# A change to a kernel

A Trainium2 kernel in Tile. Each change is traced through the code before it is run; then its result is given, and at the end why.

## The inputs

From the reference program:

~~~python
kernel_name = 'mk_pixart_seq_d1_seqx_r4_5fe24f'
~~~

The reference program's inputs, by name, type and shape:

~~~text
x: float32 [16, 256, 256]
cond_1024: float32 [16, 256]
ctx_1024: float32 [16, 256, 256]
L0_xcond_W_mod: float32 [256, 1536]
L0_xcond_b_mod: float32 [1536]
L0_xcond_W_qkv: float32 [256, 768]
L0_xcond_b_qkv: float32 [768]
L0_xcond_W_proj: float32 [256, 256]
L0_xcond_b_proj: float32 [256]
L0_xcond_W_qc: float32 [256, 256]
L0_xcond_b_qc: float32 [256]
L0_xcond_W_kvc: float32 [256, 512]
L0_xcond_b_kvc: float32 [512]
L0_xcond_W_cproj: float32 [256, 256]
L0_xcond_b_cproj: float32 [256]
L0_xcond_W_mlp1: float32 [256, 1024]
L0_xcond_b_mlp1: float32 [1024]
L0_xcond_W_mlp2: float32 [1024, 256]
L0_xcond_b_mlp2: float32 [256]
~~~

## The kernel

This version passes the check below. Parts that the changes do not touch are left out, as marked.

~~~python
from collections import defaultdict
from itertools import chain
from contextlib import ExitStack
import concourse.bass as bass
import concourse.tile as tile
from concourse import mybir
from concourse.masks import make_identity
from concourse._compat import with_exitstack
F32 = mybir.dt.float32
F32R = mybir.dt.float32r
AF = mybir.ActivationFunctionType
ALU = mybir.AluOpType
AX = mybir.AxisListType
P = 128
EPS = 1e-6
@with_exitstack
def pixart_block(
    ctx: ExitStack,
    tc: tile.TileContext,
    x, cond, ctxt,
    W_mod, b_mod, W_qkv, W_proj, b_proj, W_qc, W_kvc,
    W_cproj, b_cproj, W_mlp1, W_mlp2, b_mlp2, bias_rows,
    out,
):
    nc = tc.nc
    B, N, H = x.shape
    NH = 16
    HD = H // NH
    SCALE = HD ** -0.5
    NT = N // P
    KC = H // P
    MLP = W_mlp1.shape[1]
    NF = MLP // P
    class InOrder:
        def __init__(self, eng, on):
            self.eng, self.on = eng, on
        def __getattr__(self, op):
            f = getattr(self.eng, op)
            def issue(*a, **k):
                i = f(*a, **k)
                return tc.keep_in_program_order(i) if self.on else i
            return issue
    E_ = {'CUT': 8, 'LN': {'s': 'pool', 'c': 'pool', 'q': 'pool'}, 'ON': (1, 1, 1), 'L0': -16, 'L1': 1, 'S0': -7, 'A0': 0, 'T0': 1, 'S1': 5, 'A1': 7, 'L2': 9, 'T1': 9, 'S2': 32, 'AP': 23, 'DV': (0, 1), 'HP': (1, 0), 'BZ': {}, 'AV': {1: [(1, 2), (1, 3)], 9: [(0, 0), (0, 1)]}, 'AHEAD': (0, 0, 0, 0, 0, 2), 'TW': {(21, 6): 'cb', (23, 5): 'u0', (23, 7): 'u1', (25, 2): 'u2', (27, 3): 'u3', (27, 7): 'h2a', (28, 0): 'l2 h0p u5', (28, 2): 'h1p', (28, 4): 'h3p', (28, 7): 'u4 u6', (29, 0): 'l3d', (29, 1): 'l0', (29, 2): 'l1', (29, 7): 'h5p', (30, 1): 'u7 h6d h7p', (30, 3): 'h4p', (31, 1): 'l4 l6d', (31, 2): 'l5d x2', (31, 4): 'l7', (31, 7): 'b2'}, 'BE': 'G0 av P g0 A1 G1 G2 N1 F7 g1 S0 PF s2 G3 aT aL p2 a2 G4 x3 b3 S1 S2 T2 C r0 G5 S3 G6 S4 s3 CF x4 F8 g2 G7 S5 F9 p3 S6 G8 a3 r1 G9 F10 G10 T3 g3 b4 S7 s4 F11 S8 S9 F12 G11 p4 a4 F13 r2 S10 G12 x5', 'XP': 1, 'IL': 1, 'MF': 0, 'SH': 4, 'RAMP': 1, 'HA': 1, 'MP': 16, 'W': (7, 1, 0, 0), 'PRE': 'load z0kp silu b12 turn brow L0a z0qp L0b b4 L0d T0t hik scale lok sc1 lg L1a b5 T0h L1b T0l ld2 one0 shift b3 K0a bk hiq lc L1d lp L2a K0m loq K0h T1t K0y0p T1h K0l K0x0 bq hiv K0l0 T1l z1qp K0x1 K0l1 Q0a Q0m K1a K0y1p lov Q0h Q0l Q0x1 K1b Q0l0 bv z1kp V0a Q0l1 Q0x0 Q1a Q1b L2b Q1y0 K1x0 V0b K1l b9 Q0y0p Q0y1p Q1l', 'SL': {(-1, 0): 'L2c ld3 K1l0 K1y1', (-1, 1): 'Q1l0 T2t Q1y1 V1a T2h Q1x0 K1l1 K1x1 T2p', (-1, 2): 'wm V1b Q1x1 z2kp vone', (-1, 3): 'ga K1y0', (-1, 4): 'pb M0 Q1l1 ld4 gs L3a', (-1, 5): 'L3b L3p one1', (-1, 6): 'one2 K2a L3c K2m', (-1, 7): 'z2qp mods cb', (0, 0): 'gm lx sp0', (0, 2): 'sp1 sc2', (0, 3): 'sp3', (0, 6): 'sp2', (1, 4): 'sp4'}}
    PE = InOrder(nc.tensor, True)
    ACT, DVE, POOL, SP = (InOrder(e, True) for e in (nc.scalar, nc.vector, nc.gpsimd, nc.sync))
    const = ctx.enter_context(tc.tile_pool(name="const", bufs=1))
    work = ctx.enter_context(tc.tile_pool(name="work", bufs=2))
    dram = ctx.enter_context(tc.tile_pool(name="dram", bufs=2, space=bass.MemoryType.DRAM))
    psum = ctx.enter_context(tc.tile_pool(name="psum", bufs=2, space=bass.MemoryType.PSUM))
    LONG, SHORT = "gen", "tr"
    ps_turn = [0]
    def ps_gen(name, tag=None):
        if tag is None and ps_turn[0] is not None:
            ps_turn[0] ^= 1
            tag = (SHORT, LONG)[ps_turn[0]]
        tag = tag or SHORT
        return psum.tile([P, 512], F32, tag=tag, name=name, bufs=2)
    wz = const.tile([P, P], F32, name="wz")
    DVE.memset(wz, 0.0)
    ident = const.tile([P, P], F32, name="ident")
    make_identity(nc, ident)
    mhalf = const.tile([P, 2], F32, name="mhalf")
    POOL.memset(mhalf, -0.5)
    big = [const.tile([P, 2, 8, N], F32R, name=f"big{i}") for i in range(3)]
    vts = [const.tile([P, NT, NH, 32], F32, name=f"v{i}") for i in range(3)]
    mxs = [const.tile([P, 160], F32, name=f"mx{i}") for i in range(3)]
    for t_ in mxs:
        POOL.memset(t_, 0.0)
    wself = const.tile([P, 16, H], F32R, name="wself")
    ones = const.tile([8, N], F32, name="ones")
    DVE.memset(ones, 1.0)
    BMOD, BQKV, BQC, BKVC, BM1 = 0, 12, 18, 20, 24
    ct_ = work.tile([B, 2, H], F32, tag="qkh", name="c_sb", bufs=3)
    c_sb, th = ct_[:, 0], ct_[:, 1]
    SP.dma_start(c_sb, cond)
    X = {}
    def tok(ap, b):
        return ap[b].rearrange("(t p) h -> p t h", p=P)
    def load_x(b):
        X[b] = work.tile([P, NT, H], F32, tag="x", name=f"x_{b}", bufs=5)
        SP.dma_start(X[b], tok(x, b))
    brow = const.tile([32, P], F32, name="brow")
    def stage(w_ap, c0, name, tag="pt", bufs=5, t=None, q=SP):
        if t is None:
            t = work.tile([P, KC, H], F32, tag=tag, name=name, bufs=bufs)
        q.dma_start(t, w_ap[:, c0:c0 + H].rearrange("(k p) c -> p k c", p=P))
        return t
    def split(hi, lo, src, eng=POOL, hp=0):
        (DVE, POOL, ACT)[E_['HP'][hp]].tensor_copy(hi, src) if E_['HP'][hp] < 2 else ACT.copy(hi, src)
        eng.tensor_tensor(lo, src, hi, ALU.subtract)
    def wtile(name, c):
        return [const.tile([P, KC, c], F32R, name=f"{name}{s}") for s in ("h", "l")]
# ... lines 93 to 95 left out
    cpT = const.tile([P, 12, B], F32, name="cpT")
    bqkv = const.tile([P, 6, B], F32, name="bqkv")
    sc1 = const.tile([P, 2, 2, B], F32, name="sc1")
    bT = const.tile([P, 32], F32, name="bT")
    sT = const.tile([P, KC, B], F32, name="sT")
    cb = const.tile([P, H], F32, name="cb")
    gd = dram.tile([B, 4, H], F32, name="gd", bufs=1)
    cd = dram.tile([1, H], F32, name="cd", bufs=1)
    st = psum.tile([P, 2, 512], F32, tag="st", name="st", bufs=1)
    sp = [psum.tile([P, 512], F32, tag=f"s{r}", name=f"s{r}", bufs=1) for r in range(2)]
# ... lines 106 to 119 left out
    def busy(n, where):
        for _ in range(n):
            PE.matmul(where[:, :P], wz, wz, start=True, stop=True)
    ts = [work.tile([P, 2, KC, H], F32, tag="pt", name=f"wf{i}", bufs=5) for i in range(3)]
    wm0, wm1, wk, wq, wv = (ts[i // 2][:, i % 2] for i in range(5))
    dummy = const.tile([P, 2], F32, name="dummy")
    def f_load():
        X[0] = work.tile([P, NT, H], F32, tag="x", name="x_0", bufs=5)
        ACT.dma_start(X[0], tok(x, 0))
        stage(W_mod, H, "", t=wm1)
        SP.dma_start(brow, bias_rows)
        stage(W_qkv, H, "", t=wk)
        stage(W_mod, 0, "", t=wm0)
        stage(W_qkv, 0, "", t=wq)
        load_x(1)
        stage(W_qkv, 2 * H, "", t=wv)
    def f_silu():
        ACT.activation(dummy, mhalf, AF.Tanh)
        ACT.activation(th, c_sb, AF.Tanh, scale=0.5)
        DVE.scalar_tensor_tensor(th, th, 1.0, c_sb, ALU.add, ALU.mult)
    def f_turn():
        pst = st[:, 1, 480:]
        for k in range(KC):
            PE.transpose(pst[:, k * B:(k + 1) * B], th[:, k * P:(k + 1) * P], ident[:B, :B])
        ACT.mul(sT.rearrange("p k b -> p (k b)"), pst[:, :KC * B], 0.5)
    def f_brow():
        pst = sp[1][:, :32]
        PE.transpose(pst[:, :32], brow, ident[:32, :32])
        ACT.copy(bT, pst[:, :32])
    def f_scale():
        cols(cpT[:, 2:4], [wm1], sT, bT[:, BMOD + 2:BMOD + 4], "scale")
    def f_sc1():
        DVE.tensor_scalar(sc1[:, 0], cpT[:, 2:4], 1.0, None, ALU.add)
    def f_shift():
        cols(cpT[:, 0:2], [wm0], sT, bT[:, BMOD:BMOD + 2], "shift")
    def f_b(i):
        w = (wq, wk, wv)[i]
        cols(bqkv[:, 2 * i:2 * i + 2], [w], cpT, bT[:, BQKV + 2 * i:BQKV + 2 * i + 2], "b" + "qkv"[i])
    def f_hi(i):
        ACT.copy((Wq, Wk, Wv)[i][0], (wq, wk, wv)[i])
    def f_lo(i):
        w = (Wq, Wk, Wv)[i]
        (POOL if i < 2 else DVE).tensor_tensor(w[1], (wq, wk, wv)[i], w[0], ALU.subtract)
    gA = []
    def f_loads_g():
        gb = work.tile([B, 2, 2, H], F32, tag="pt", name="gb", bufs=5)
        gA.extend([gb[:, 0], gb[:, 1], stage(W_mod, 2 * H, "wga", "g", 3)])
        SP.dma_start(gA[1][:, 0], b_mod[2 * H:3 * H].partition_broadcast(B))
    def f_loads_p():
        gA.append(stage(W_proj, 0, "wp_f", "g", 3))
        SP.dma_start(gA[1][:, 1], b_proj.partition_broadcast(B))
    cB = []
    def f_loads_c():
        cB.extend([const.tile([1, H], F32, name="bc"), stage(W_cproj, 0, "wcp_f", "x1", 7)])
        SP.dma_start(cB[0], b_cproj.partition_broadcast(1))
    def f_ga():
        pst = ps_gen("ps_ga")
        for k in range(KC):
            PE.matmul(pst[:B, :H], sT[:, k], gA[2][:, k], start=(k == 0), stop=(k == KC - 1))
        DVE.tensor_tensor(gA[0][:, 0], pst[:B, :H], gA[1][:, 0], ALU.add)
    def f_pb():
        pst = ps_gen("ps_pb")
        for k in range(KC):
            PE.matmul(pst[:B, :H], bqkv[:, 4 + k], gA[3][:, k], start=(k == 0), stop=(k == KC - 1))
        DVE.tensor_tensor(gA[0][:, 1], pst[:B, :H], gA[1][:, 1], ALU.add)
    def f_gs():
        POOL.tensor_tensor(gA[0][:, 1], gA[0][:, 1], gA[0][:, 0], ALU.mult)
        SP.dma_start(gd[:, 0:2], gA[0])
    def f_cb():
        pst = ps_gen("ps_cb")
        for k in range(KC):
            PE.matmul(pst[:1, :H], bT[:, BKVC + 2 + k:BKVC + 3 + k], cB[1][:, k],
                      start=(k == 0), stop=(k == KC - 1))
        DVE.tensor_tensor(cB[0], pst[:1, :H], cB[0], ALU.add)
        SP.dma_start(cd, cB[0])
    def f_loads_x():
        cB.extend([stage(W_kvc, 0, "wkc_f", "g", 3), stage(W_qc, 0, "wqc_f", "c", 2),
                   stage(W_kvc, H, "wvc_f", "x1", 7)])
    def f_split(i):
        w = (Wp, Wkc, Wqc, Wvc, Wcp)[i]
        split(w[0], w[1], (gA, cB, cB, cB, cB)[i][(3, 2, 3, 4, 1)[i]])
    wm = []
    def f_wm():
        wm.extend(stage(W_mod, c * H, f"wmod{c}", "x1", 7) for c in (3, 4))
        gm.append(stage(W_mod, 5 * H, "wmod5", "x1", 7))
        gm.append(work.tile([B, 2, H], F32, tag="x1", name="gB", bufs=7))
        SP.dma_start(gm[1][:, 0], b_mod[5 * H:6 * H].partition_broadcast(B))
        SP.dma_start(gm[1][:, 1], b_mlp2.partition_broadcast(B))
    gm = []
    def f_gm():
        w, gB = gm
        pst = ps_gen("ps_gm")
        for k in range(KC):
            PE.matmul(pst[:B, :H], sT[:, k], w[:, k], start=(k == 0), stop=(k == KC - 1))
        DVE.tensor_tensor(gB[:, 0], pst[:B, :H], gB[:, 0], ALU.add)
        POOL.tensor_tensor(gB[:, 1], gB[:, 1], gB[:, 0], ALU.mult)
        SP.dma_start(gd[:, 2:4], gB)
    def f_mods():
        cols(cpT[:, 6:10], wm, sT, bT[:, BMOD + 6:BMOD + 10], "mods", ps_gen("ps_mods"))
    def f_sc2():
        DVE.tensor_scalar(sc1[:, 1], cpT[:, 8:10], 1.0, None, ALU.add)
    class Box:
        pass
    def layernorm(src, name):
        o = Box()
        def stats():
            o.st = work.tile([P, NT, 6], F32, tag="bnst", name=f"st_{name}")
            for t in range(NT):
                DVE.bn_stats(o.st[:, t], src()[:, t])
        def rstd(power=True):
            o.mv = work.tile([P, NT, 2], F32, tag="bnmv", name=f"mv_{name}")
            for t in range(NT):
                DVE.bn_aggr(o.mv[:, t], o.st[:, t])
            o.rs = work.tile([P, NT], F32, tag="rstd", name=f"rs_{name}")
            if power:
                o.pow()
        def pow():
            POOL.tensor_scalar(o.rs, o.mv[:, :, 1], EPS, None, ALU.add)
            POOL.tensor_tensor(o.rs, o.rs, mhalf, ALU.pow)
        def apply(eng=E_['LN'].get(name[0])):
            o.xn = work.tile([P, NT, H], F32, tag="xn", name=f"xn_{name}", bufs=3)
            for t in range(NT):
                if eng == "act":
                    ACT.activation(o.xn[:, t], src()[:, t], AF.Identity, bias=o.nb[:, t:t + 1],
                                   scale=o.rs[:, t:t + 1])
                else:
                    (DVE if eng == "dve" else POOL).tensor_scalar(
                        o.xn[:, t], src()[:, t], o.mv[:, t, 0:1], o.rs[:, t:t + 1],
                        ALU.subtract, ALU.mult)
        def shift():
            o.nb = work.tile([P, NT], F32, tag="nb", name=f"nb_{name}")
            POOL.tensor_scalar(o.nb, o.mv[:, :, 0], -1.0, None, ALU.mult)
            POOL.tensor_tensor(o.nb, o.nb, o.rs, ALU.mult)
        o.steps, o.pow, o.shift = [stats, rstd, apply], pow, shift
        return o
    def whole(pieces, o):
        for i, p in enumerate(pieces):
            PE.transpose(o.ps[:, i * P:(i + 1) * P], p, ident)
    HALF = 0.53
    def after(name):
        gate = PE.nop()
        tc.add_manual_dep(gate.ins, name, mybir.DependencyInfo(
            mybir.DependencyClass.Sync, mybir.DependencyReason.DATA), reason="one bank, two halves of the array")
    def half_turns(pieces, o):
        done = []
        def half(h):
            rows = slice(64 * h, 64 * h + 64)
            for i, p in enumerate(pieces):
                if i == 0 and done:
                    after(done[0])
                ins = PE.transpose(o.ps[:, i * P + 64 * h:i * P + 64 * h + 64], p[rows], ident[rows, rows])
                if i == len(pieces) - 1:
                    done.append(ins.ins.name)
                yield HALF
        return half(0), half(1)
    def transposed(src, name, scale=None, pool=False, bias=None):
        o = Box()
        def pieces():
            o.ps = ps_gen(f"psT_{name}", SHORT)
            return [src()[:, t, f * P:(f + 1) * P] for f in range(KC) for t in range(NT)]
        def turn():
            whole(pieces(), o)
        def halves():
            return half_turns(pieces(), o)
        def evac():
            y = o.y = work.tile([P, KC, N], F32, tag="y", name=f"y_{name}", bufs=2)
            if scale is None:
                ACT.copy(y.rearrange("p k n -> p (k n)"), o.ps)
            else:
                for f in range(KC):
                    ACT.activation(y[:, f], o.ps[:, f * N:(f + 1) * N], AF.Identity, scale=scale[f],
                                   bias=bias[f] if bias else 0.0)
        def cut():
            hi = work.tile([P, KC, N], F32R, tag="xTh", name=f"xTh_{name}", bufs=5)
            lo = work.tile([P, KC, N], F32R, tag="xTl", name=f"xTl_{name}", bufs=5)
            o.xT = (hi, lo)
            POOL.tensor_copy(hi, o.y)
            POOL.tensor_tensor(lo, o.y, hi, ALU.subtract)
        def high():
            hi = work.tile([P, KC, N], F32R, tag="xTh", name=f"xTh_{name}", bufs=5)
            lo = work.tile([P, KC, N], F32R, tag="xTl", name=f"xTl_{name}", bufs=5)
            o.xT = (hi, lo)
            if scale is None:
                ACT.copy(hi.rearrange("p k n -> p (k n)"), o.ps)
            else:
                for f in range(KC):
                    ACT.activation(hi[:, f], o.ps[:, f * N:(f + 1) * N], AF.Identity, scale=scale[f])
        def low():
            hi, lo = o.xT
            if scale is None:
                DVE.tensor_tensor(lo.rearrange("p k n -> p (k n)"), o.ps,
                                  hi.rearrange("p k n -> p (k n)"), ALU.subtract)
            else:
                for f in range(KC):
                    DVE.scalar_tensor_tensor(lo[:, f], o.ps[:, f * N:(f + 1) * N], scale[f],
                                             hi[:, f], ALU.mult, ALU.subtract)
        def low_pool():
            hi, lo = o.xT
            y = work.tile([P, KC, N], F32, tag="y", name=f"y_{name}", bufs=2)
            if scale is None:
                ACT.copy(y.rearrange("p k n -> p (k n)"), o.ps)
            else:
                for f in range(KC):
                    ACT.activation(y[:, f], o.ps[:, f * N:(f + 1) * N], AF.Identity, scale=scale[f])
            POOL.tensor_tensor(lo, y, hi, ALU.subtract)
        o.parts = [turn, high, low]
        o.low_pool, o.low_dve = low_pool, low
        o.turn, o.high, o.low = turn, high, low_pool if pool else low
        o.halves, o.evac, o.cut = halves, evac, cut
        return o
    def mm3(dst, W, f, xT):
        n = 0
        for k in range(KC):
            for a, b in ((W[0], xT[0]), (W[0], xT[1]), (W[1], xT[0])):
                PE.matmul(dst, a[:, k, f * P:(f + 1) * P], b[:, k],
                          start=(n == 0), stop=(n == 3 * KC - 1))
                n += 1
    def mm3_tok(dst, xT, t, W, kn=KC, start=True, stop=True):
        n = 0
        for k in range(kn):
            for a, b in ((xT[0], W[0]), (xT[0], W[1]), (xT[1], W[0])):
                PE.matmul(dst, a[:, k, t * P:(t + 1) * P], b[:, k],
                          start=(start and n == 0), stop=(stop and n == 3 * kn - 1))
                n += 1
    def lane(o, half):
        rows = slice(half * 64, half * 64 + 64)
# ... lines 346 to 363 left out
    def lane0(x):
        if x:
            x.ps, x.fresh = ps_gen(f"ps_{x.name}", LONG), True
        return lane(x, 0) if x else iter(())
    def lane1(y):
        return lane(y, 1) if y else iter(())
    def take(it, n):
        for _ in range(n):
            yield next(it, 1)
    def beside(a, b):
        ab, at = [chain(*a), chain(*b)], [0, 0]
        while min(at) < 1e9:
            i = at[1] < at[0]
            at[i] += next(ab[i], 1e9)
    def to_stack(W, src, bias, dst, which, name):
# ... lines 379 to 381 left out
        def first():
            o.ps = ps_gen(f"ps_{name}", LONG)
            mm3(o.ps[:, 0:N], W, 0, src.xT)
        def third():
            mm3(o.ps[:, N:], W, 1, src.xT)
        def second():
            third()
            high()
        def high():
            o.hi = work.tile([P, KC, N], F32R, tag="qkh", name=f"h_{name}", bufs=3)
            for f in range(KC):
                ACT.activation(o.hi[:, f], o.ps[:, f * N:(f + 1) * N], AF.Identity, bias=bias[f])
        def low():
            o.lo = work.tile([P, KC, N], F32R, tag="qkl", name=f"l_{name}", bufs=3)
            for f in range(KC):
                DVE.scalar_tensor_tensor(o.lo[:, f], o.ps[:, f * N:(f + 1) * N], bias[f], o.hi[:, f],
                                         ALU.add, ALU.subtract)
        def low_pool():
            o.lo = work.tile([P, KC, N], F32R, tag="qkl", name=f"l_{name}", bufs=3)
            y = work.tile([P, KC, N], F32, tag="A", name=f"y_{name}", bufs=1)
            for f in range(KC):
                ACT.activation(y[:, f], o.ps[:, f * N:(f + 1) * N], AF.Identity, bias=bias[f])
            POOL.tensor_tensor(o.lo, y, o.hi, ALU.subtract)
        def send(f, part, q=SP):
            row = f * 64 + ((0, 3 - lo_row)[part] if part < 2 else lo_row)
            q.dma_start(dst[row:row + 4 * HD - 3:4].bitcast(F32), (o.hi if part < 2 else o.lo)[:, f].bitcast(F32))
        def send_all():
            for part in range(3):
                for f in range(KC):
                    send(f, part)
# ... lines 412 to 414 left out
        o.low_pool = low_pool
        o.high, o.low = high, low
        o.send_high = lambda: [send(f, part) for part in range(2) for f in range(KC)]
        o.send_low = lambda: [send(f, 2) for f in range(KC)]
        o.steps = [first, second, lambda: (low(), send_all())]
        return o
    def to_v(W, src, vt, name):
        o = Box()
        o.W, o.src, o.tok, o.name = W, src, True, f"v_{name}"
        def first():
            o.ps = ps_gen(f"psv_{name}", SHORT)
            mm3_tok(o.ps[:, 0:H], src.xT, 0, W)
        def second():
            mm3_tok(o.ps[:, H:], src.xT, 1, W)
            keep()
        def keep():
            ACT.copy(vt[:, :, :, 0:HD], o.ps.rearrange("p (t h i) -> p t h i", t=NT, h=NH))
        o.steps = [first, second]
        o.keep = keep
        return o
    X1 = {}
    G = {}
    X2d = dram.tile([B, N, H], F32, name="x2d", bufs=1)
    def load(u):
        if u.kind == "s":
            load_x(u.b)
        elif u.kind == "m":
            mlp_load(u.b)
        else:
            u.ct = work.tile([P, NT, H], F32, tag="c", name=f"c_{u.b}")
            SP.dma_start(u.ct, tok(ctxt, u.b))
    def bc_t(ap):
        return ap.unsqueeze(1).to_broadcast([P, NT, H])
    def build_pre(u):
        b = u.b
        u.mx = mxs[u.n % 3]
        if u.kind == "s":
            ln = layernorm(lambda: X[b], f"s{b}")
            u.ln = [ln]
            T = transposed(lambda: ln.xn, f"s{b}", [sc1[:, 0, f, b:b + 1] for f in range(KC)])
# ... lines 455 to 458 left out
        else:
            lc = layernorm(lambda: u.ct, f"c{b}")
            lx = layernorm(lambda: X1[b], f"q{b}")
            u.ln = [lc, lx]
            Tc = transposed(lambda: lc.xn, f"c{b}", pool=True)
            Tx = transposed(lambda: lx.xn, f"q{b}", pool=True)
            u.T = [Tc, Tx]
            u.K = to_stack(Wkc, Tc, [bT[:, BKVC + f:BKVC + f + 1] for f in range(KC)], u.k, 1, f"kc{b}")
            u.Q = to_stack(Wqc, Tx, [bT[:, BQC + f:BQC + f + 1] for f in range(KC)], u.q, 0, f"qc{b}")
            u.V = to_v(Wvc, Tc, u.v, f"c{b}")
    def build_post(u):
        b, name = u.b, f"{u.kind}{u.b}"
        W = Wp if u.kind == "s" else Wcp
        o = Box()
        def begin():
            if u.kind == "c":
                return
            G[b] = work.tile([P, 2, H], F32, tag="g", name=f"g_{b}", bufs=3)
            SP.dma_start(G[b].rearrange("p a h -> p (a h)"),
                         gd[b, 0:2].rearrange("a h -> (a h)").partition_broadcast(P))
        def gate():
            if u.kind == "c":
                return
            o.xg = work.tile([P, NT, H], F32, tag="x1", name=f"xg_{b}", bufs=7)
            POOL.tensor_tensor(o.xg, X[b], bc_t(G[b][:, 1]), ALU.add)
        def pieces(hf):
            o.ps = ps_gen(f"psA{hf}_{name}", SHORT)
            return [u.oT[hf][:, r, t * P:(t + 1) * P] for t in range(NT) for r in range(2)]
        def turn(hf):
            whole(pieces(hf), o)
        def halves(hf):
            return half_turns(pieces(hf), o)
        def norm(hf):
            if hf == 0:
                o.A = work.tile([P, NT, H], F32, tag="A", name=f"A_{name}", bufs=1)
            pv = o.ps.rearrange("p (x h c) -> p x h c", x=4, h=4)
            rc = work.tile([P, 4, 4, 1], F32, tag="rc", name=f"rc{hf}_{name}")
            DVE.reciprocal(rc, pv[:, :, :, HD:HD + 1])
            A = o.A.rearrange("p t (r f) -> p (t r) f", r=2)[:, :, 64 * hf:64 * hf + 64]
            DVE.tensor_tensor(A.rearrange("p x (h i) -> p x h i", h=4),
                              pv[:, :, :, 0:HD], rc.to_broadcast([P, 4, 4, HD]), ALU.mult)
        aT = transposed(lambda: o.A, f"a{name}", pool=True)
        def proj(half):
            if half == 0:
                o.ps = ps_gen(f"psP_{name}")
            for t in range(NT):
                for k in range(KC):
                    for a, b in (((1, 0),) if half else ((0, 0), (0, 1))):
                        PE.matmul(o.ps[:, t * H:(t + 1) * H], aT.xT[a][:, k, t * P:(t + 1) * P], W[b][:, k],
                                  start=(half == t == k == b == 0), stop=(half == 1 and t == NT - 1 and k == KC - 1),
                                  skip_group_check=True)
        def end():
            t1 = work.tile([P, NT, H], F32, tag="t1", name=f"t1_{name}")
            o.t1 = t1
            ACT.copy(t1.rearrange("p t h -> p (t h)"), o.ps)
        def add():
            t1 = o.t1
            if u.kind == "s":
                POOL.tensor_tensor(t1, t1, bc_t(G[b][:, 0]), ALU.mult)
                X1[b] = o.xg
                POOL.tensor_tensor(X1[b], o.xg, t1, ALU.add)
            else:
                POOL.tensor_tensor(t1, t1, X1[b], ALU.add)
                o.out = t1
        def store():
            if u.kind == "c":
                SP.dma_start(tok(X2d, b), o.out)
        def finish():
            o.out = work.tile([P, NT, H], F32, tag="t1", name=f"t1_{name}")
            DVE.tensor_tensor(o.out.rearrange("p t h -> p (t h)"), o.ps,
                              X1[b].rearrange("p t h -> p (t h)"), ALU.add)
            store()
        o.finish = finish
        o.W, o.src, o.tok, o.name = W, aT, True, f"P_{name}"
        o.aT, o.begin, o.gate, o.turn, o.norm, o.proj, o.end, o.add, o.store = aT, begin, gate, turn, norm, proj, end, add, store
        u.post, o.halves, o.n = o, halves, u.n
    def heads(g):
        return [(par, 2 * g + j) for j in range(2) for par in range(2)]
    turn_of_s = [0]
    def side(home, r):
        return home[r] if isinstance(home, (list, tuple)) else home[:, r]
    def s_tile(u, g, par, t, bank=None, home=sp):
# ... lines 541 to 545 left out
        for j in range(2):
            PE.matmul(side(home, bank)[:, j * N:(j + 1) * N],
                      u.q[par * 64:par * 64 + 63, 2 * g + j, t * P:(t + 1) * P],
                      u.k[par * 64:par * 64 + 63, 2 * g + j, :], start=True, stop=True)
            if j == 0:
                yield 1
        mx = u.mx[:, 128 * (g // 2):128 * (g // 2) + 16].rearrange("p (r a t) -> p r a t", r=2, a=4)
        a = slice(2 * (g % 2), 2 * (g % 2) + 2)
        if alone or apart:
            DVE.tensor_reduce(mx[:, par, a, t], side(home, bank).rearrange("p (j n) -> p j n", j=2),
# ... lines 556 to 559 left out
        yield 1
    def m_part(u, hf):
        u.pm = ps_gen(f"psm_{u.n}_{hf}", SHORT)
        PE.transpose(u.pm[:, :P], u.mx[:, 32 * hf:32 * hf + P], ident)
        m_send(u, hf)
    def m_halves(u, hf):
        o = Box()
        o.ps = u.pm = ps_gen(f"psm_{u.n}_{hf}", SHORT)
        return half_turns([u.mx[:, 32 * hf:32 * hf + P]], o)
    def m_send(u, hf):
        m = work.tile([P, P], F32R, tag="m", name=f"m_{u.n}_{hf}", bufs=1)
        at = 96 * hf
        ACT.mul(m[at:at + 16], u.pm[at:at + 16, :P], -1.0)
        SP.dma_start(u.q[63:128:64, 4 * hf:4 * hf + 4, :].bitcast(F32), m[at:at + 16].bitcast(F32))
    def t_part(u, pair, par, st):
        for c in range(NT):
            PE.matmul(side(st, par)[:, c * N:(c + 1) * N],
                      u.k[par * 64:par * 64 + 64, pair, c * P:(c + 1) * P],
                      u.q[par * 64:par * 64 + 64, pair, :], start=True, stop=True)
            if c == 0:
                yield 1
        yield 1
    def exp(u, pair, st):
        u.pt[pair] = work.tile([P, 2, NT, N], F32, tag="pt", name=f"pt_{u.n}_{pair}", bufs=5)
        if isinstance(st, list):
            for r in range(2):
                ACT.activation(u.pt[pair][:, r].rearrange("p c n -> p (c n)"), st[r], AF.Exp, scale=SCALE)
            return
        ACT.activation(u.pt[pair].rearrange("p r c n -> p (r c n)"), st.rearrange("p r n -> p (r n)"),
                       AF.Exp, scale=SCALE)
    later = []
    def exps():
        for f in later:
            f()
        later.clear()
    def in_turn(*pieces):
        for _ in range(2):
            for f in pieces:
                next(f)
    def av_part(u, g):
        if g % 2 == 0:
            u.po = ps_gen(f"o_{u.n}_{g}", SHORT).rearrange("p (g n) -> p g n", g=2)
        for c in range(NT):
            for h in range(4):
                par, pair = g % 2, g // 2 * 4 + h
                PE.matmul(u.po[h * 32:(h + 1) * 32, g % 2], u.v[:, c, par * 8 + pair], u.pt[pair][:, par, c],
                          start=(c == 0), stop=(c == NT - 1), tile_position=(0, h * 32))
        if g % 2 == 1:
            oT = work.tile([P, 2, N], F32, tag="oT", name=f"oT_{u.n}_{g}")
            last = u.n == nu - 1 and g == 3
            (DVE.tensor_copy if last else ACT.copy)(oT.rearrange("p g n -> p (g n)"),
                                                    u.po.rearrange("p g n -> p (g n)"))
            u.oT.append(oT)
# ... lines 613 to 623 left out
        u.oT, u.pt = [], {}
        units.append(u)
    nu = len(units)
    M = {}
    def mlp_load(b):
        m = M[b] = M.get(b) or Box()
        if not hasattr(m, "h"):
            m.h, m.hT, m.kept = {}, {}, []
        m.xt = work.tile([P, NT, H], F32, tag="x" if b > 1 else "c", name=f"x2_{b}", bufs=5 if b > 1 else 2)
        SP.dma_start(m.xt, tok(X2d, b))
        m.ln = layernorm(lambda: m.xt, f"m{b}")
    def mlp_bias(b):
        POOL.tensor_tensor(M[b].xt, M[b].xt, bc_t(cb), ALU.add)
    def mlp_stats(b, power=False):
        M[b].ln.steps[0]()
        M[b].ln.steps[1](power)
    def mlp_apply(b):
        M[b].ln.steps[2]("dve")
    def mlp_gates(b):
        m = M[b]
        m.g = work.tile([P, 2, H], F32, tag="g", name=f"gm_{b}", bufs=3)
        SP.dma_start(m.g.rearrange("p a h -> p (a h)"),
                     gd[b, 2:4].rearrange("a h -> (a h)").partition_broadcast(P))
    def mlp_residual(b):
        m = M[b]
        m.xg = work.tile([P, NT, H], F32, tag="x1", name=f"xmg_{b}", bufs=7)
        DVE.tensor_tensor(m.xg, m.xt, bc_t(m.g[:, 1]), ALU.add)
    def mlp_T(b):
# ... lines 652 to 657 left out
        y = work.tile([P, KC, N], F32, tag="y", name=f"xTf_m{b}", bufs=2)
# ... lines 659 to 670 left out
    TURN = 6
    def mlp_turn(b):
        m = M[b]
        m.z = work.tile([P, 4, KC, NT * 32], F32, tag="xn", name=f"z_{b}", bufs=3)
        m.y = work.tile([P, 4, KC, NT * 32], F32, tag="y", name=f"yT_{b}", bufs=2)
        for t in range(NT):
            DVE.transpose(m.z[:, :, :, 32 * t:32 * t + 32].rearrange("p j k c -> p k j c"),
                          m.ln.xn[:, t].rearrange("p (k c j) -> p k j c", k=KC, j=4))
        for a in range(4):
            SP.dma_start(m.y[:, a].rearrange("p k c -> p (k c)"),
                         m.z[32 * a:32 * a + 32].rearrange("r j k c -> r j (k c)"))
    def mlp_turned(b):
        m = M[b]
        hi, lo = m.xT = (Wkc, Wqc)[b % 2]
        for f in range(KC):
            DVE.tensor_scalar(m.z[:, :, f], m.y[:, :, f], sc1[:, 1, f, b:b + 1],
                              cpT[:, 6 + f, b:b + 1], ALU.mult, ALU.add)
        y = m.z.rearrange("p a k c -> p k a c")
        hi, lo = [w.rearrange("p k (a c) -> p k a c", a=4) for w in (hi, lo)]
        DVE.tensor_copy(hi, y)
        DVE.tensor_tensor(lo, y, hi, ALU.subtract)
    NCH = NF // 2
    def mlp_first(b, c):
        ph = ps_gen(f"ph_{b}_{c}", LONG).rearrange("p (j n) -> p j n", j=2)
        for j in range(2):
            mm3(ph[:, j], W1, 2 * c + j, M[b].xT)
        M[b].h[c] = ph
# ... lines 698 to 700 left out
        def keep():
            kept = park() if callable(park) else park
            for j in range(2):
                f = BM1 + 2 * c + j
                ACT.activation(kept[:, j], o.ps[:, j * N:(j + 1) * N], AF.Identity, bias=bT[:, f:f + 1])
            M[b].h[c] = kept
            M[b].kept.append(c)
        o.high = o.keep = keep
        o.low = o.send_high = o.send_low = lambda: None
        return o
    def ahead_of_mlp(n, b):
        u = Box()
        u.n, u.kind, u.b = n, "m", b
        m = M[b] = M.get(b) or Box()
        if not hasattr(m, "h"):
            m.h, m.hT, m.kept = {}, {}, []
        return u
    def mlp_gelu(b, c):
# ... lines 719 to 722 left out
        hf, hh, hl = [work.tile([P, 2, N], t, tag=tag, name=f"{n}_{b}_{c}", bufs=bufs)
# ... lines 724 to 737 left out
    def mlp_second(b, c):
# ... lines 739 to 743 left out
        if done:
            t1 = work.tile([P, NT, H], F32, tag="t1", name=f"mt_{b}")
            y = work.tile([P, NT, H], F32, tag="x1", name=f"y_{b}", bufs=7)
# ... lines 747 to 764 left out
    def tail_word(w):
# ... lines 766 to 772 left out
        if c == "u":
            if j < 4:
                wf[j] = stage(W_mlp1, j * H, f"w1_{j}", "x")
            else:
                wf[j] = work.tile([P, 2, H], F32, tag="x", name=f"w2_{j}", bufs=5)
# ... lines 778 to 787 left out
    at = defaultdict(list)
    u0, u1 = units[:2]
    def one_rows(i):
        for par in range(2):
            SP.dma_start(big[i][par * 64 + 63:par * 64 + 64, 1].bitcast(F32), ones)
    u2 = units[2]
    word = {}
# ... lines 795 to 805 left out
    for n, v in (("0", u0), ("1", u1), ("2", u2)):
        word["T" + n + "t"], word["T" + n + "h"], word["T" + n + "l"] = v.T[0].parts
        word["T" + n + "p"] = v.T[0].low_pool
        for c in "KQ":
            o = getattr(v, c)
            word[c + n + "l"] = o.parts[2]
            word[c + n + "m"], word[c + n + "h"] = o.third, o.high
            word[c + n + "p"] = o.low_pool
            for f in range(KC):
                for q, k in enumerate("xyl"):
                    word[f"{c}{n}{k}{f}"] = lambda o=o, q=q, f=f: o.send(f, q)
                    word[f"{c}{n}{k}{f}p"] = lambda o=o, q=q, f=f: o.send(f, q, POOL)
            word[c + n + "s"] = lambda o=o: [o.send(f, q) for f in range(KC) for q in range(3)]
    for n in range(2):
# ... lines 820 to 825 left out
    for n in range(3):
        for h, c in enumerate("qk"):
            for e, q in (("", DVE), ("p", POOL)):
                word[f"z{n}{c}{e}"] = lambda n=n, h=h, q=q: q.memset(big[n][:, h].bitcast(F32), 0.0)
    for n in range(40):
        word[f"b{n}"] = lambda n=n: busy(n, sp[0])
        word[f"d{n}"] = lambda n=n: busy(n, ps_gen("ps_warm", SHORT))
        word[f"c{n}"] = lambda n=n: busy(n, st[:, 1])
    for n in (2, 3, 4):
        word[f"ld{n}"] = lambda n=n: load(units[n])
    u3 = units[3]
    for k, f in zip("abpc", (u3.ln[0].steps[0], lambda: u3.ln[0].steps[1](False), u3.ln[0].pow, u3.ln[0].steps[2])):
        word["L3" + k] = f
    word["M0"] = lambda: m_part(u0, 0)
    for i in range(5):
        word[f"sp{i}"] = lambda i=i: f_split(i)
    word["vone"] = lambda: [POOL.memset(v[:, :, :, HD:], 1.0) for v in vts]
    for n, f in (("load", f_load), ("silu", f_silu), ("turn", f_turn), ("brow", f_brow),
                 ("scale", f_scale), ("sc1", f_sc1), ("shift", f_shift),
                 ("lg", f_loads_g), ("lp", f_loads_p), ("lc", f_loads_c), ("lx", f_loads_x),
                 ("ga", f_ga), ("pb", f_pb), ("gs", f_gs), ("cb", f_cb),
                 ("wm", f_wm), ("mods", f_mods), ("sc2", f_sc2), ("gm", f_gm)):
        word[n] = f
# ... lines 849 to 853 left out
    for p, ws in E_['SL'].items():
        at[p] += [word[w] for w in ws.split()]
    ACT.on, POOL.on, SP.on = E_['ON']
    tail = []
    for i in range(3):
        b = i if i < 2 else 0
        u = ahead_of_mlp(nu + i, b)
        u.T, u.ln = [], []
# ... lines 862 to 867 left out
        def park(i, c):
            tag = places[i][c]
            if isinstance(tag, tuple):
                return lambda: work.tile([P, 2, N], F32, tag=tag[0], name=f"hk_{i}_{c}", bufs=tag[1])
            return tag if tag is None else vts[2].rearrange("p t (a h) i -> p t a (h i)", a=2)[:, tag]
        u.K = to_hidden(b, 0 if i < 2 else 3, M[b].src, park(i, 0))
        if i < 2:
            u.Q, u.V = to_hidden(b, 1, M[b].src, park(i, 1)), to_hidden(b, 2, M[b].src, park(i, 2))
        tail.append(u)
    def unit(n):
        return units[n] if 0 <= n < nu else None
    def later_unit(n):
        return tail[n - nu] if nu <= n < nu + len(tail) else unit(n)
    def visit(n, k, home=sp):
        v, e = unit(n + 1), k
        s = t = none
        if v:
            s = [s_tile(v, e // 2, par, e % 2, par, home) for par in range(2)]
        if n >= 0:
            bank = sp if n == nu - 1 and k % 2 else st
            t = [t_part(units[n], k, par, bank) for par in range(2)]
            later.append(lambda: exp(units[n], k, bank))
        return s, t
    none = (), ()
    PLAN = [
        ("kh", "s t m1", "m1 t s", "m1s kH E o1 add gate kl"),
        ("c1", "s t Q12", "t P2 s P10", "L1 ld kL E"),
        ("", "s t T pe A1 V3", "s t Q4 T A1 Q1", "hadd E L2 Te Tc c2"),
        ("", "s t V9", "Q1 t s Q6", "E n1"),
        ("qh store", "s t", "s t qH", "E L3 o0 ql qL"),
        ("", "t s a E m0 K6", "t s V4 a m0 V2", "ae ac m0s e5 lc s1"),
        ("", "s t K1 A0 K5 U E", "V2 t s V4 U A0", "begin e6 Vk Ue s6"),
        ("", "s t P12", "K2 t s K1 K9", "E n0 Uc s7 e7"),
    ]
    lanes = {}
    def beat(n, k):
        if n < 0:
            s, t = visit(n, k, (st, sp)[k % 2])
            beside([s[0]], [s[1]])
            return
        cur, prev, nxt = unit(n), unit(n - 1), unit(n + 1)
        q2, q3, q4 = (v if v and v.n >= m else None
                      for v, m in zip(map(later_unit, (n + 2, n + 3, n + 4)), (1, 2, 3)))
        p1, p2, p3 = (v and v.post for v in map(unit, (n - 1, n - 2, n - 3)))
        whole_p = prev and prev.n == nu - 2
        if p2 and p2.n > nu - 3:
            p2 = None
        if p3 and p3.n > nu - 4:
            p3 = None
        lc = q4 if q4 and q4.kind == "c" else None
        ls = q4 if q4 and q4.kind in ("s", "m") and q4.ln else None
        lx = q3 if q3 and q3.kind == "c" else None
        late = lx and lx.b in (0, B - 2, B - 1)
        early = lc if lc and lc.b not in (0, B - 2, B - 1) else None
        c5 = unit(n + 5)
        ln = lambda v, i: lambda *a: v.ln[i].steps
        def attention(v, hf):
            if v:
                av_part(v, 2 * hf)
                av_part(v, 2 * hf + 1)
        on = lambda v, f: f if v else lambda: None
        T1 = lx and (lx.T[1],)
        do = {
            "E": exps, "o1": lambda: attention(prev, 1), "o0": lambda: attention(cur, 0),
            "kh": on(q2, lambda: q2.K.high()), "kl": on(q2, lambda: q2.K.low()),
            "kH": on(q2, lambda: q2.K.send_high()), "kL": on(q2, lambda: q2.K.send_low()),
            "qh": on(q2 and hasattr(q2, "Q"), lambda: q2.Q.high()), "ql": on(q2 and hasattr(q2, "Q"), lambda: q2.Q.low()),
            "qH": on(q2 and hasattr(q2, "Q"), lambda: q2.Q.send_high()), "qL": on(q2 and hasattr(q2, "Q"), lambda: q2.Q.send_low()),
            "Vk": on(q2 and hasattr(q2, "V"), lambda: q2.V.keep()),
            "m1s": lambda: m_send(cur, 1), "m0s": on(nxt, lambda: m_send(nxt, 0)),
            "Te": on(q3 and q3.T, lambda: q3.T[0].evac()), "Tc": on(q3 and q3.T, lambda: q3.T[0].cut()),
            "Ue": on(lx, lambda: lx.T[1].evac()), "Uc": on(lx, lambda: lx.T[1].cut()),
            "ae": on(p1, lambda: p1.aT.evac()), "ac": on(p1, lambda: p1.aT.cut()),
            "n1": on(p1, lambda: p1.norm(1)), "n0": lambda: cur.post.norm(0),
            "pe": on(p2, lambda: p2.end()), "hadd": on(p2 and (p2.n == nu - 3), lambda: (p2.add(), p2.store())),
            "add": on(p3, lambda: p3.add()), "gate": on(p1, lambda: p1.gate()),
            "store": on(p3, lambda: p3.store()), "begin": lambda: cur.post.begin(),
            "ld": on(ls and n > 0, lambda: load(ls)),
            "lc": on(c5 and c5.kind == "c", lambda: load(c5)),
            "c1": on(lc, lambda: lc.ln[0].steps[0]()),
            "c2": on(lc or ls and ls.kind == "m", lambda: [f() for f in lc.ln[0].steps[1:]] if lc else mlp_bias(ls.b)),
            "s1": on(ls, lambda: ls.ln[0].steps[0]()),
            "s6": on(ls, lambda: ls.ln[0].steps[1]()),
            "s7": on(ls, lambda: ls.ln[0].steps[2]()),
            "e5": on(early, lambda: early.ln[1].steps[0]()),
            "e6": on(early, lambda: early.ln[1].steps[1]()),
            "e7": on(early, lambda: early.ln[1].steps[2]()),
            "L1": on(late, lambda: lx.ln[1].steps[0]()), "L2": on(late, lambda: (lx.ln[1].steps[1](), lx.ln[1].shift())),
            "L3": on(late, lambda: lx.ln[1].steps[2]("act")),
        }
        turn = {
            "m1": lambda: m_halves(cur, 1), "m0": on(nxt, lambda: m_halves(nxt, 0)),
            "T": on(q3 and q3.T, lambda: q3.T[0].halves()),
            "U": on(lx, lambda: lx.T[1].halves()),
            "A1": on(p1, lambda: p1.halves(1)), "A0": lambda: cur.post.halves(0),
            "a": on(p1, lambda: p1.aT.halves()),
        }
        on_x = {"Q": (q2, "Q"), "V": (q2, "V"), "K": (q3, "K"), "P": (None if whole_p else p1, None)}
        on_y = {"Q": (q2, "Q"), "V": (q2, "V"), "K": (q3, "K"), "P": (p2, None)}
        def piece(word, i, visits, made):
# ... lines 968 to 981 left out
            else:
                if word not in made:
                    made[word] = turn[word]() or none
                yield from made[word][i]
        before, x, y, then = PLAN[k]
# ... lines 987 to 996 left out
    for n in range(-1, nu):
        ACT.on = E_['ON'][0] or n >= nu - 1
        for k in range(8):
            beat(n, k)
            for f in at[n, k]:
                f()
            for w in E_['TW'].get((n, k), "").split():
                tail_word(w)
    last, o, q = units[-1], units[-1].post, units[-2].post
    chunks = [(b, c) for b in range(B) for c in range(NCH)]
    M[0].h[3] = tail[2].K.ps.rearrange("p (j n) -> p j n", j=2)
    for b in range(2):
        M[b].xT = M[b].src.xT
    done = {
        "av": lambda: (av_part(last, 2), av_part(last, 3)), "P": lambda: (q.proj(0), q.proj(1)), "PF": q.finish,
        "A1": lambda: o.turn(1), "N1": lambda: o.norm(1), "aT": o.aT.turn, "aL": lambda: (o.aT.high(), o.aT.low_dve()),
        "C": lambda: (o.proj(0), o.proj(1)), "CF": o.finish,
    }
    ACT.on = True
    for w in E_['BE'].split():
        done[w]() if w in done else tail_word(w)
    for i, (b, c) in list(enumerate(chunks))[12:]:
        ACT.on = i < E_['AP']
# ... lines 1020 to 1054 left out
_P = 'L0_xcond_'
_INS = ['x', 'cond_1024', 'ctx_1024'] + [_P + n for n in (
    'W_mod', 'b_mod', 'W_qkv', 'W_proj', 'b_proj', 'W_qc', 'W_kvc',
    'W_cproj', 'b_cproj', 'W_mlp1', 'W_mlp2', 'b_mlp2')] + ['bias_rows']
_OUTS = [((16, 256, 256), 'float32')]
def _layout(inputs):
    import numpy as _np
    def heads_inner(a):
        s = a.shape
        return a.reshape(s[:-1] + (s[-1] // 128, 8, 16)).swapaxes(-1, -2).reshape(s)
# ... lines 1065 to 1072 left out
def kernel(**inputs):
# ... lines 1074 to 1080 left out
    for name, a in _layout(inputs).items():
        arrays[f"in_{name}_dram"] = a
        args.append(nc.dram_tensor(f"in_{name}_dram", a.shape, _mybir.dt.from_np(a.dtype), kind="ExternalInput").ap())
    for i, (shape, dtype) in enumerate(_OUTS):
        dt = _mybir.dt.from_np(_np.dtype(dtype))
        args.append(nc.dram_tensor(f"out_{i}_dram", shape, dt, kind="ExternalOutput").ap())
# ... lines 1087 to 1091 left out
~~~

## The check

Each version is built for the chip and then run in the instruction-level simulator with its race detector on. The run must end, and the outputs must be finite and agree with the reference within bounds. A version can fail by a data race, a semaphore race, a deadlock, NaN or inf, wrong values, a read of memory that it has not written, or a refusal by the build. The simulator fills memory that was never written with NaN and refuses most reads of bytes that still belong to an earlier tile. Tile gives a tile its slot at its first write; tiles of one tag take their slots in the order in which the code first writes them, while other ready work may be reordered; a deadlock over slots is found when the kernel is built.

## Change 1, to the kernel above

~~~diff
--- before.py
+++ after.py
@@ -428,7 +428,7 @@
             mm3_tok(o.ps[:, H:], src.xT, 1, W)
             keep()
         def keep():
-            ACT.copy(vt[:, :, :, 0:HD], o.ps.rearrange("p (t h i) -> p t h i", t=NT, h=NH))
+            ACT.copy(vt[:, :, :, 0:32:2], o.ps.rearrange("p (t h i) -> p t h i", t=NT, h=NH))
         o.steps = [first, second]
         o.keep = keep
         return o
@@ -481,23 +481,26 @@
                 return
             o.xg = work.tile([P, NT, H], F32, tag="x1", name=f"xg_{b}", bufs=7)
             POOL.tensor_tensor(o.xg, X[b], bc_t(G[b][:, 1]), ALU.add)
-        def pieces(hf):
-            o.ps = ps_gen(f"psA{hf}_{name}", SHORT)
-            return [u.oT[hf][:, r, t * P:(t + 1) * P] for t in range(NT) for r in range(2)]
-        def turn(hf):
-            whole(pieces(hf), o)
-        def halves(hf):
-            return half_turns(pieces(hf), o)
-        def norm(hf):
+        def lift(hf):
             if hf == 0:
-                o.A = work.tile([P, NT, H], F32, tag="A", name=f"A_{name}", bufs=1)
-            pv = o.ps.rearrange("p (x h c) -> p x h c", x=4, h=4)
-            rc = work.tile([P, 4, 4, 1], F32, tag="rc", name=f"rc{hf}_{name}")
-            DVE.reciprocal(rc, pv[:, :, :, HD:HD + 1])
-            A = o.A.rearrange("p t (r f) -> p (t r) f", r=2)[:, :, 64 * hf:64 * hf + 64]
-            DVE.tensor_tensor(A.rearrange("p x (h i) -> p x h i", h=4),
-                              pv[:, :, :, 0:HD], rc.to_broadcast([P, 4, 4, HD]), ALU.mult)
-        aT = transposed(lambda: o.A, f"a{name}", pool=True)
+                o.N = work.tile([P, 2, N], F32, tag="A", name=f"N_{name}", bufs=1)
+                o.S = work.tile([P, 32], F32, tag="rc", name=f"S_{name}")
+            rows = slice(64 * hf, 64 * hf + 64)
+            SP.dma_start(o.S[rows], u.oT[hf][1:128:32].rearrange("h r (j e) -> h (r j) e", e=32))
+            SP.dma_start(o.N[rows].rearrange("p r n -> p (r n)"), u.oT[hf][0:127:2].rearrange("p r n -> p (r n)"))
+        def recip():
+            DVE.reciprocal(o.S, o.S)
+        def put():
+            o.rd = dram.tile([P, 32], F32, tag="rd", name=f"rd_{name}", bufs=3)
+            SP.dma_start(o.rd, o.S)
+        def get():
+            o.R = work.tile([P, 2, N], F32, tag="y", name=f"R_{name}", bufs=2)
+            SP.dma_start(o.R.rearrange("p r n -> p (r n)"),
+                         o.rd.rearrange("(a j) e -> a (j e)", j=16).unsqueeze(1).to_broadcast([8, 16, 512]))
+        def norm(eng=POOL):
+            eng.tensor_tensor(o.N, o.N, o.R, ALU.mult)
+            aT.y = o.N
+        aT = transposed(None, f"a{name}", pool=True)
         def proj(half):
             if half == 0:
                 o.ps = ps_gen(f"psP_{name}")
@@ -530,8 +533,9 @@
             store()
         o.finish = finish
         o.W, o.src, o.tok, o.name = W, aT, True, f"P_{name}"
-        o.aT, o.begin, o.gate, o.turn, o.norm, o.proj, o.end, o.add, o.store = aT, begin, gate, turn, norm, proj, end, add, store
-        u.post, o.halves, o.n = o, halves, u.n
+        o.lift, o.recip, o.put, o.get = lift, recip, put, get
+        o.aT, o.begin, o.gate, o.norm, o.proj, o.end, o.add, o.store = aT, begin, gate, norm, proj, end, add, store
+        u.post, o.n = o, u.n
     def heads(g):
         return [(par, 2 * g + j) for j in range(2) for par in range(2)]
     turn_of_s = [0]
@@ -839,7 +843,7 @@
     word["M0"] = lambda: m_part(u0, 0)
     for i in range(5):
         word[f"sp{i}"] = lambda i=i: f_split(i)
-    word["vone"] = lambda: [POOL.memset(v[:, :, :, HD:], 1.0) for v in vts]
+    word["vone"] = lambda: [POOL.memset(v[:, :, :, 1:32:2], 1.0) for v in vts]
     for n, f in (("load", f_load), ("silu", f_silu), ("turn", f_turn), ("brow", f_brow),
                  ("scale", f_scale), ("sc1", f_sc1), ("shift", f_shift),
                  ("lg", f_loads_g), ("lp", f_loads_p), ("lc", f_loads_c), ("lx", f_loads_x),
@@ -890,14 +894,14 @@
         return s, t
     none = (), ()
     PLAN = [
-        ("kh", "s t m1", "m1 t s", "m1s kH E o1 add gate kl"),
-        ("c1", "s t Q12", "t P2 s P10", "L1 ld kL E"),
-        ("", "s t T pe A1 V3", "s t Q4 T A1 Q1", "hadd E L2 Te Tc c2"),
-        ("", "s t V9", "Q1 t s Q6", "E n1"),
-        ("qh store", "s t", "s t qH", "E L3 o0 ql qL"),
-        ("", "t s a E m0 K6", "t s V4 a m0 V2", "ae ac m0s e5 lc s1"),
-        ("", "s t K1 A0 K5 U E", "V2 t s V4 U A0", "begin e6 Vk Ue s6"),
-        ("", "s t P12", "K2 t s K1 K9", "E n0 Uc s7 e7"),
+        ("kh", "s t m1", "m1 t s", "m1s kH E o1 d1 add gate kl"),
+        ("c1", "s t Q12", "t P2 s P10", "L1 ld kL E rc rw"),
+        ("", "s t T pe V3", "s t Q4 T Q1", "hadd E L2 Te Tc c2 rr"),
+        ("", "s t V9", "Q1 t s Q6", "E"),
+        ("qh store", "s t", "s t qH", "E L3 o0 ql qL ym"),
+        ("", "t s E m0 K6", "t s V4 m0 V2", "ac m0s e5 lc s1"),
+        ("", "s t K1 K5 U E", "V2 t s V4 U", "begin e6 d0 Vk Ue s6"),
+        ("", "s t P12", "K2 t s K1 K9", "E Uc s7 e7"),
     ]
     lanes = {}
     def beat(n, k):
@@ -937,8 +941,9 @@
             "m1s": lambda: m_send(cur, 1), "m0s": on(nxt, lambda: m_send(nxt, 0)),
             "Te": on(q3 and q3.T, lambda: q3.T[0].evac()), "Tc": on(q3 and q3.T, lambda: q3.T[0].cut()),
             "Ue": on(lx, lambda: lx.T[1].evac()), "Uc": on(lx, lambda: lx.T[1].cut()),
-            "ae": on(p1, lambda: p1.aT.evac()), "ac": on(p1, lambda: p1.aT.cut()),
-            "n1": on(p1, lambda: p1.norm(1)), "n0": lambda: cur.post.norm(0),
+            "d1": on(p1, lambda: p1.lift(1)), "d0": lambda: cur.post.lift(0),
+            "rc": on(p1, lambda: p1.recip()), "rw": on(p1, lambda: p1.put()), "rr": on(p1, lambda: p1.get()),
+            "ym": on(p1, lambda: p1.norm()), "ac": on(p1, lambda: p1.aT.cut()),
             "pe": on(p2, lambda: p2.end()), "hadd": on(p2 and (p2.n == nu - 3), lambda: (p2.add(), p2.store())),
             "add": on(p3, lambda: p3.add()), "gate": on(p1, lambda: p1.gate()),
             "store": on(p3, lambda: p3.store()), "begin": lambda: cur.post.begin(),
@@ -959,8 +964,6 @@
             "m1": lambda: m_halves(cur, 1), "m0": on(nxt, lambda: m_halves(nxt, 0)),
             "T": on(q3 and q3.T, lambda: q3.T[0].halves()),
             "U": on(lx, lambda: lx.T[1].halves()),
-            "A1": on(p1, lambda: p1.halves(1)), "A0": lambda: cur.post.halves(0),
-            "a": on(p1, lambda: p1.aT.halves()),
         }
         on_x = {"Q": (q2, "Q"), "V": (q2, "V"), "K": (q3, "K"), "P": (None if whole_p else p1, None)}
         on_y = {"Q": (q2, "Q"), "V": (q2, "V"), "K": (q3, "K"), "P": (p2, None)}
@@ -1009,7 +1012,7 @@
         M[b].xT = M[b].src.xT
     done = {
         "av": lambda: (av_part(last, 2), av_part(last, 3)), "P": lambda: (q.proj(0), q.proj(1)), "PF": q.finish,
-        "A1": lambda: o.turn(1), "N1": lambda: o.norm(1), "aT": o.aT.turn, "aL": lambda: (o.aT.high(), o.aT.low_dve()),
+        "A1": lambda: o.lift(1), "N1": lambda: (o.recip(), o.put()), "aT": o.get, "aL": lambda: (o.norm(), o.aT.cut()),
         "C": lambda: (o.proj(0), o.proj(1)), "CF": o.finish,
     }
     ACT.on = True
~~~

### Trace

**Step 1. The diff, hunk by hunk.**
- `keep` in `to_v`: the ACT copy writes the even columns of `vt` (`0:32:2`) instead of `0:HD`.
- `build_post`: the PE transposes (`turn`, `halves`) and the DVE `norm` go. `lift`, `recip`, `put`, `get` and a POOL `norm` come. Tags: `A` (N, bufs 1), `rc` (S, bufs 2), DRAM `rd` (bufs 3), `y` (R, bufs 2). `transposed` gets src `None`.
- Exported names: `o.turn` and `o.halves` go; `lift`, `recip`, `put` and `get` are added.
- `vone`: the ones move to the odd columns.
- `PLAN`, `do`, `turn`: `A1`, `A0`, `a`, `ae`, `n1`, `n0` out; `d0`, `d1`, `rc`, `rw`, `rr`, `ym` in.
- `done`: `A1`, `N1`, `aT`, `aL` are remapped for the last unit.

**Step 2. The V tile.** With H = 256 and NH = 16, HD = 16. `0:32:2` names 16 columns, which matches `i` = 16 in the PSUM view. `1:32:2` names the other 16, so the two writers together cover all 32 floats of each head and share no byte. Both are fp32 SBUF writes at multiples of 4 bytes. `V0b` writes before `vone` in program order, and that overwrites nothing, since the sets are disjoint. `av_part` reads all 32 columns, so the PSUM row for head h and column c is `32h + c`: even c = 2i holds value i, odd c holds the softmax sum. Every row of `oT` is written.

**Step 3. `lift`, the sums.** `u.oT[hf][1:128:32]` selects partitions 1, 33, 65 and 97, all odd-column rows. The rearrange merges r (stride 256) with j (8 × 32 = 256), giving [4, 16, 32]. The destination is [64, 32], 2048 elements on both sides. Does `dma_start` take unequal shapes? `mlp_turn` of the passing code sends `[32, 4, 128]` into a `[128, 128]` view, so unequal shapes with equal counts in order can pass. The Trainium skill's SBUF page says partitions come from dim 0 only; here the source steps 32 rows in dim 0 and its later dims remain inside the row (512 floats). S row is `64hf + 16h + 8r + j`, column e, for token n = 32j + e.

**Step 4. `lift`, the values.** `0:127:2` gives partitions 0, 2, …, 126, which is 64 rows, into `o.N[rows]`, also 64 rows × 512. Row q = 16h + i, so N holds partition `64hf + 16h + i`, free (r, n). What did the old path yield? A's feature was `128r + 64hf + 16h + i`, and its transpose put chunk k = r on partition `64hf + 16h + i`. The same layout results, so `proj` sees the features in the order it expects.

**Step 5. The reciprocals.** `rd` is [128, 32]; `(a j) e -> a (j e)` with j = 16 gives [8, 512], where a = 4hf + h and the free index is 32(8r + j) + e = 256r + n. Broadcasting 16 times fills partitions 16a + i. For a = 5, i = 3: partition 83 = 64 + 16 + 3, that is hf = 1, h = 1, i = 3, which is N's row for the same head. The zero step is on the source side, which the DMA page of the Trainium skill allows; the destination names each element once.

**Step 6. Are both halves present before use?** For a middle unit 10: `o0` at (10, 4) makes `oT[0]`, `d0` at (10, 6) reads it. At (11, 0) the list is `o1 d1`, so `oT[1]` exists before `lift(1)`. `rc rw` follow at (11, 1), `rr` at (11, 2), `ym` at (11, 4), `ac` at (11, 5). Rows 0–63 and 64–127 of S and N are thus both written before `recip` and `norm`. For unit 0, `p1` is None at n = 0 and `on` returns an empty function; `d0` acts on `cur`. For unit 31, `d0` runs at (31, 6), and `BE` has `av … A1 … N1 … aT aL … C` in that order. Each remapped entry resolves: `o.get` is exported before `done` is built.

**Step 7. Is DRAM ordered?** `put` and `get` both issue on SP, and the skill's DMA page says one queue does not order two DMAs. `rd` is a pool tile, so Tile inserts the completion wait between its write and its read, as for `gd` and `X2d`.

**Step 8. Slots.** Tag `A`, bufs 1: N of unit n is first written at (n, 6). N of unit n−1 is last read by `cut` at (n, 5), earlier in code. In `to_stack`, `o.low` is the DVE `low`, so its `A` tile is not called by the plan. Tag `rc`: S lives from (n, 6) to (n+1, 1); at most one is live, out of two slots. `oT`, bufs 2: hf 0 was read by `d0` two beats before the next tile. Tag `y`: R lives from (n+1, 2) to (n+1, 4); `Te`/`Tc` precede `rr` in the same list and `Ue` comes at k = 6, so two slots hold. In `BE`, `get` and `norm` adjoin. Could a parked hidden tile or a gelu tile take `y` in the tail? `places`, `mlp_gelu` and `tail_word` are left out; not guessed at.

**Step 9. Queue cycles.** SP `d1` waits for ACT's copy of `oT`; DVE `recip` waits for that DMA; SP `rw` waits for DVE; POOL `ym` waits for R. Each awaited instruction is earlier in program order, so the in-order queues contain no cycle along this chain.

**Step 10. Operands and names.** `norm` multiplies two SBUF tiles on POOL, no PSUM. `recip` is SBUF in place, [128, 32]. `aT.y = o.N` supplies `o.y` for `cut`, which writes `xT` before `proj`. `transposed(None)` calls `src()` only inside `pieces`, and no remaining printed word reaches `aT.turn` or `aT.halves`. `PLAN` keeps no `A0`, `A1`, `a`, `ae`, `n0` or `n1`; `piece` is partly left out, but its `turn[word]` lookups lose only words removed from the plan.

**Step 11. PSUM and space.** Removed `SHORT` tiles were tagged explicitly, so `ps_turn` does not shift, and pressure on `tr` falls. The removed PE halves carried their own `after` gate inside `half_turns`; no other instruction waits on it. S adds 64 B per slot over the old 16 floats, 128 B in all; the total cannot be formed from the printed lines.

**Step 12. Weighing.** No fault follows from the printed lines. The riskiest new access is the read of `rd` through the 16-fold broadcast; the index map `(a j) e -> a (j e)` closes its values and Tile's dependency on the `rd` tile its order. The residual doubt is the extra `y` tile in the tail with its unseen users. The forecast is that the version passes.

Verdict before the run: it passes the check (chance of passing: 79 in 100).

### Result

The version failed with a data race.

~~~text
PsumBankConflict: PSUM bank conflict (core 0): PE WRITE(psT_q0_1766) and the earlier PE WRITE(psT_q0_1766) both use PSUM bank 5, partitions 0-31, and nothing orders them: the earlier instruction is PE instruction #934 and engine PE is only synchronized with PE instructions through #900. PSUM collision: two Tensor Engine matmuls from different row tiles (stationary operands at SBUF partitions 0 and 64, tiling mode 64x128) write the same PSUM bank quadrant (partitions 0-127 and 0-127) without ordering. The PE array runs different row tiles of one tiling mode concurrently; on trn2 this is NRT error 1004 (PSUM_COLLISION) at 4 or more fp32 columns per matmul and silently wrong sums at 1-2 columns.
Prior Instruction I-1767 :  PE Matmult out=[dt.float32@psT_q0_1766_set:[[512, 128], [1, 64]]] in=[dt.float32@ident_68_set:[[128, 64], [1, 64]], dt.float32@xn_q0_1674_set:[[512, 64], [1, 128]]] start_tensor_calc=True stop_tensor_calc=True is_transpose=True tile_size=(64, 128) tile_position=(0, 0) 
Current Instruction I-1768 :  PE Matmult out=[dt.float32@psT_q0_1766_set+64:[[512, 128], [1, 64]]] in=[dt.float32@ident_68_set+8256:[[128, 64], [1, 64]], dt.float32@xn_q0_1674_set+32768:[[512, 64], [1, 128]]] start_tensor_calc=True stop_tensor_calc=True is_transpose=True tile_size=(64, 128) tile_position=(64, 0) 
~~~

## Trying a fix

The message names two transposes into `psT_q0_1766`: prior I-1767 at row tile 0, current I-1768 at row tile 64, with no order between them. They are the two halves of `U`. `half_turns` calls `after` only if one half has finished before the other starts. Counting `s` and `t` as 2 each, lane words by their digits and a four-piece half as 4 × 0.53 = 2.12, old x had `U` at 12.12 and y at 10 to 12.12. Change 1 dropped `A0` from `s t K1 A0 K5 U E`, so both now start at 10; `beside` alternates them while `done` is empty. The repair can separate the halves. Moving x's `U` into the vacated place gives 5 to 7.12, and y keeps its order. `m1`, `T` and `m0` remain separated.

~~~diff
--- before.py
+++ after.py
@@ -901,5 +901,5 @@
         ("qh store", "s t", "s t qH", "E L3 o0 ql qL ym"),
         ("", "t s E m0 K6", "t s V4 m0 V2", "ac m0s e5 lc s1"),
-        ("", "s t K1 K5 U E", "V2 t s V4 U", "begin e6 d0 Vk Ue s6"),
+        ("", "s t K1 U K5 E", "V2 t s V4 U", "begin e6 d0 Vk Ue s6"),
         ("", "s t P12", "K2 t s K1 K9", "E Uc s7 e7"),
     ]
~~~

The x half ends at 7.12 and the y half begins at 10, so `done` holds its last transpose and the gate is issued. The split of `K` after one step stood there before, around `A0`, and no tile or byte is added. The `tr` bank that `U` needs was used by the `o0` output, copied out two beats earlier. What remains is a second fault in the new DMA path or in the unseen users of tag `y` in the tail. Chance of passing: 77 in 100.

The patched version passed the check.

The run confirms that parting the halves clears the report and that no second fault shows in the check; the patched version was not run on a chip. The totals behind "both now start at 10" take one unit per lane word step, which rests on the left-out lines of `lane` and `piece`. The patch cures the fault and keeps the whole change. `half_turns` itself still makes no gate for interleaved halves.

## Why change 1 failed

The rule comes from `if i == 0 and done`: one half must be wholly issued before the other begins, or no gate is made. Before the change, `A0` in the x lane alone kept `U`'s halves apart. The patch makes `after` emit a real Sync dependency. A chip would be harmed too: the PSUM page of the Trainium skill reports error 1004 for different row tiles of one tiling mode writing one bank and quadrant, with no order between them, at 4 or more columns (64 here).

The trace in hindsight. Step 11 fell short: "The removed PE halves carried their own `after` gate inside `half_turns`; no other instruction waits on it." That sentence holds, but it looked only for waits on the removed instructions. It took for granted that the remaining halves keep their gates, and never checked that those gates depend on how the lanes are paced. Step 10 likewise treated the edited `PLAN` rows as a list of names to resolve. Step 12 then drew the false conclusion "No fault follows from the printed lines", and it placed the risk in the `rd` read and the `y` tile instead of in the lane pacing.

The printed `if i == 0 and done`, `HALF = 0.53` and `i = at[1] < at[0]` were enough, at one unit per matmul step, to recount the remaining words; that unit cost is itself not printed.

The new `lift`, `put` and `get` path, checked at length, was not what the message reported, and the patched version leaves it unchanged.

To carry over. When work is removed from one of two paced lanes, recount when each remaining pair of row-tile halves starts and ends. A gate made only if the other half has already been issued disappears when the halves interleave.
